# A change to a kernel

A Trainium2 kernel in raw Bass. Each change is traced through the code before it is run; then its result is given, and at the end why.

## The inputs

The reference program's inputs, by name, type and shape:

~~~text
x: float32 [4, 256, 128]
ctx_512: float32 [4, 1601, 64]
L0_attn_Wq: float32 [128, 256]
L0_attn_Wk: float32 [128, 256]
L0_attn_Wv: float32 [128, 256]
L0_attn_Wo: float32 [256, 128]
L0_xattn_Wk: float32 [128, 128]
L0_xattn_bk: float32 [128]
L0_xattn_Wq: float32 [128, 128]
L0_xattn_bq: float32 [128]
L0_xattn_Wv: float32 [128, 128]
L0_xattn_bv: float32 [128]
L0_xattn_Wck: float32 [64, 128]
L0_xattn_bck: float32 [128]
L0_xattn_Wcq: float32 [128, 128]
L0_xattn_bcq: float32 [128]
L0_xattn_Wcv: float32 [64, 128]
L0_xattn_bcv: float32 [128]
L0_xattn_Wp: float32 [128, 128]
L0_xattn_bp: float32 [128]
L0_ffn_gate_W: float32 [8, 128]
L0_ffn_W_gate: float32 [8, 512, 128]
L0_ffn_W_up: float32 [8, 512, 128]
L0_ffn_W_down: float32 [8, 128, 512]
L1_attn_w_qkv: float32 [3072, 128]
L1_attn_w_fproj: float32 [64, 32]
L1_attn_b_fproj: float32 [64]
L1_attn_w_out: float32 [128, 1024]
L1_attn_b_out: float32 [128]
L1_xattn_ln1_g: float32 [128]
L1_xattn_ln1_b: float32 [128]
L1_xattn_ln2_g: float32 [128]
L1_xattn_ln2_b: float32 [128]
L1_xattn_a1_wq: float32 [16, 128, 32]
L1_xattn_a1_wk: float32 [16, 128, 32]
L1_xattn_a1_wv: float32 [16, 128, 32]
L1_xattn_a1_li1_w: float32 [512, 128]
L1_xattn_a1_li1_b: float32 [128]
L1_xattn_a1_lnx_g: float32 [128]
L1_xattn_a1_lnx_b: float32 [128]
L1_xattn_a1_lny_g: float32 [128]
L1_xattn_a1_lny_b: float32 [128]
L1_xattn_a1_ln3_g: float32 [128]
L1_xattn_a1_ln3_b: float32 [128]
L1_xattn_a1_li2_w: float32 [128, 512]
L1_xattn_a1_li2_b: float32 [512]
L1_xattn_a1_li3_w: float32 [512, 128]
L1_xattn_a1_li3_b: float32 [128]
L1_xattn_a2_wq: float32 [16, 128, 32]
L1_xattn_a2_wk: float32 [16, 64, 32]
L1_xattn_a2_wv: float32 [16, 64, 32]
L1_xattn_a2_li1_w: float32 [512, 128]
L1_xattn_a2_li1_b: float32 [128]
L1_xattn_a2_lnx_g: float32 [128]
L1_xattn_a2_lnx_b: float32 [128]
L1_xattn_a2_lny_g: float32 [64]
L1_xattn_a2_lny_b: float32 [64]
L1_xattn_a2_ln3_g: float32 [128]
L1_xattn_a2_ln3_b: float32 [128]
L1_xattn_a2_li2_w: float32 [128, 512]
L1_xattn_a2_li2_b: float32 [512]
L1_xattn_a2_li3_w: float32 [512, 128]
L1_xattn_a2_li3_b: float32 [128]
L1_ffn_centroids: float32 [8, 128]
L1_ffn_ln_g: float32 [8, 128]
L1_ffn_ln_b: float32 [8, 128]
L1_ffn_w1: float32 [8, 512, 128]
L1_ffn_b1: float32 [8, 512]
L1_ffn_w2: float32 [8, 128, 512]
L1_ffn_b2: float32 [8, 128]
~~~

## The kernel

This version passes the check below. Parts that the changes do not touch are left out, as marked.

~~~python
import itertools
from contextlib import ExitStack
import numpy as np
import concourse.bass as bass
from concourse import mybir
F32 = mybir.dt.float32
BF16 = mybir.dt.bfloat16
ALU = mybir.AluOpType
ACT = mybir.ActivationFunctionType
AX = mybir.AxisListType
P = 128
B = 4
N = 256
# ... lines 14 to 16 left out
KT_CTX = -(-T_CTX // P)
# ... lines 18 to 37 left out
    def at(self, n):
        return n + self.base
    def passed(self, n):
        self.base += n
class K:
    def __init__(self):
        self.sems = {}
def columns(widths):
    at, n = {}, 0
    for name, w in widths:
        at[name] = (n, w)
# ... lines 49 to 56 left out
WX, WX_N = columns([(n, 512) for n in ("q", "k", "v", "li1", "li2", "li3")])
SECOND_HOME = {"q": "q", "li1": "k", "li2": "v", "li3": "li1"}
WC1, WC1_N = columns([("k", 512), ("v", 512)])
# ... lines 60 to 67 left out
def sub(tensor, table, name, rows=P):
    a, w = table[name]
    return tensor[0:rows, a:a + w]
# ... lines 71 to 78 left out
    k.ps = ctx.enter_context(nc.psum_tensor("ps", [P, 8, 512], F32))
    k.x = sb("x", [P, NT, C])
    k.xT = sb("xT", [P, NT * P])
# ... lines 82 to 86 left out
    k.ones = sb("ones", [P, P])
# ... lines 88 to 102 left out
        k.sems[name] = Sem(ctx, nc, name)
    sems = k.sems
    with nc.Block() as block:
        @block.sync
        def _(sp):
            for s in sems.values():
                sp.sem_inc(s.s, CREDIT)
            sp.dma_start(k.col[:, :], d["col"]).then_inc(sems["loaded"].s, 16)
            sp.dma_start(k.row[:, :], d["row"].broadcast_to([P, ROW_N])).then_inc(sems["loaded"].s, 16)
            sp.dma_start(k.x[:, :, :], d["x"].rearrange("(t p) c -> p t c", p=P)).then_inc(sems["loaded"].s, 16)
    with nc.Block() as block:
        @block.sync
        def _(sp):
            sp.wait_ge(sems["loaded"].s, sems["loaded"].at(48))
        @block.gpsimd
        def _(g):
            f = sems["filled"]
# ... lines 120 to 142 left out
    sems["filled"].passed(16)
def stage_norm(nc, k, src, dst, gain=None, shift=None):
    vec, act = k.sems["vec"], k.sems["act"]
# ... lines 146 to 171 left out
        def _(a):
            a.preload_act_table_set(EXP_LN)
            a.wait_ge(vec.s, vec.at(2))
            a.activation(k.ln_lg[:, :], k.ln_mv[:, :, 1], ACT.Ln, bias=k.eps[:, 0:1]).then_inc(act.s, 1)
            a.wait_ge(act.s, act.at(1))
            a.activation(k.ln_rs[:, :], k.ln_lg[:, :], ACT.Exp, scale=-0.5).then_inc(act.s, 1)
# ... lines 178 to 180 left out
    mm, read = k.sems["mm"], k.sems["read"]
    with nc.Block() as block:
        @block.tensor
        def _(pe):
            for t in range(NT):
                ins = pe.transpose(k.ps[:, t // 4, (t % 4) * P:(t % 4 + 1) * P], src[:, t, :], k.ident[:, :])
                if t % 4 == 3:
                    ins.then_inc(mm.s, 1)
        @block.vector
        def _(v):
            for half in range(2):
                v.wait_ge(mm.s, mm.at(half + 1))
                for dst, gain, shift in outs:
                    o = dst[:, half * 512:(half + 1) * 512]
                    if gain is None:
                        v.tensor_copy(o, k.ps[:, half, :]).then_inc(read.s, 1)
                    else:
                        v.tensor_scalar(o, k.ps[:, half, :], gain, shift, ALU.mult, ALU.add).then_inc(read.s, 1)
# ... lines 199 to 204 left out
        def _(sp):
            for dst, src in moves:
                sp.dma_start(dst, src).then_inc(loaded.s, 16)
            sp.wait_ge(loaded.s, loaded.at(16 * len(moves)))
# ... lines 209 to 212 left out
        def _(sp):
            for got, moves in loads:
                for dst, src in moves:
                    sp.dma_start(dst, src).then_inc(k.sems[got].s, 16)
# ... lines 217 to 219 left out
        def _(sp):
            sp.wait_ge(k.sems[got].s, k.sems[got].at(16 * count))
# ... lines 222 to 232 left out
        part = (Q_PART if which == "q" else K_PART)[self.passes]
        self.part = part
# ... lines 235 to 248 left out
    def store(self, sp, sem, row0, tile, col0, width):
        if self.thin:
            sp.dma_start(self.ap[:, bass.ds(row0, P), col0:col0 + width].rearrange("a r t -> r a t"),
                         tile[:, :, :]).then_inc(sem.s, 16)
            return
        for ps, slot, n, part, rep in self.moves:
            i = tile[:, part:part + 1, :].broadcast_to([P, n, width]) if rep else tile[:, part:part + n, :]
            sp.dma_start(self.ap[ps, bass.ds(row0, P), slot:slot + n, col0:col0 + width], i).then_inc(sem.s, 16)
# ... lines 257 to 280 left out
        for ps in range(self.passes):
# ... lines 282 to 287 left out
        self.G = P // self.DP
        self.NB = H // self.G
        self.ap = nc.dram_tensor(name, (B * self.NB, T, P), F32, kind="Internal").ap()
    def store(self, sp, sem, b, t0, n, tile):
        sp.dma_start(self.ap[bass.ds(b * self.NB, self.NB), t0:t0 + n, :].rearrange("k t c -> t k c"),
                     tile[0:n, :].rearrange("p (k c) -> p k c", c=P)).then_inc(sem.s, 16)
# ... lines 294 to 296 left out
    mm, read, act, vec, pool = (k.sems[n] for n in ("mm", "read", "act", "vec", "pool"))
    wrote = [k.sems["wrote%d" % n] for n in range(RING)]
    vwrote = [k.sems["vwrote%d" % n] for n in range(RING)]
    units = [(item, c) for item in heads for c in range(2)]
    U = len(units)
    NV = NT if values else 0
    stored = [0] * RING
    before = []
# ... lines 305 to 311 left out
        full = ctx.enter_context(nc.sbuf_tensor(name + "_full", [P, RING, 512], F32))
        rest = ctx.enter_context(nc.sbuf_tensor(name + "_rest", [P, RING, 512], F32))
        part = ctx.enter_context(nc.sbuf_tensor(name + "_part", [P, RING, 3, 512], BF16))
# ... lines 315 to 319 left out
                    def _(v):
                        v.memset(vt[:, :, :], 1.0)
# ... lines 322 to 369 left out
            def _(g):
                for u in range(U):
                    g.wait_ge(vec.s, vec.at(firsts(u)))
                    g.tensor_tensor(rest[:, u % RING, :], full[:, u % RING, :], part[:, u % RING, 0, :],
                                    ALU.subtract).then_inc(pool.s, 1)
# ... lines 375 to 399 left out
def stage_attention(nc, k, name, T, scale, mask, qs, ks, vals, out):
# ... lines 401 to 403 left out
    passes, R, G, DP = qs.passes, qs.R, vals.G, vals.DP
# ... lines 405 to 411 left out
    NS = BH // G
# ... lines 413 to 416 left out
        slots = [(qt, g, 1, c) for g in range(G) for qt in range(2) for c in range(4)]
# ... lines 418 to 421 left out
        slots = [(0, 0, G, 0), (1, 0, 2, 0), (1, 2, 2, 0)]
    else:
        slots = [(qt, g, 2, 0) for qt in range(2) for g in range(0, G, 2)]
    groups = [[kt] for kt in range(KT)] if G == 4 else [[0, 1]]
# ... lines 426 to 432 left out
     masked, vec, filled, divided, inverted) = (k.sems[n] for n in (
         "scores", "scores_read", "negmax", "shift_t", "shift_in", "st_ready", "exp_done", "probs_used",
         "out_read", "masked", "vec", "filled", "divided", "inverted"))
    ops = [k.sems["ops%d" % n] for n in range(NBUF)]
    arrived = [k.sems["values%d" % n] for n in range(2)]
    NDMA = 12 if paired else qs.loads + ks.loads
# ... lines 439 to 443 left out
    with ExitStack() as ctx:
        def sb(n, shape, dtype=F32):
            return ctx.enter_context(nc.sbuf_tensor(name + "_" + n, shape, dtype))
        TOP = 64 + KR if paired else SR + NSH
        qb = sb("qb", [TOP, NBUF, passes, GC, N], dt)
        kflat = sb("kb", [TOP, NBUF * passes * GC * T], dt)
        kb = kflat[:, :].rearrange("p (n a g t) -> p n a g t", n=NBUF, a=passes, g=GC)
        qz = sb("qz", [TOP, NBUF, GC, N], dt) if paired else None
        vs = sb("vs", [P, 2, KT, P])
        prob = sb("prob", [P, 2, 1024])
        pm = sb("pm", [P, 2, 2, G, P]) if mask == "after" else None
        mxp = sb("mxp", [P, 2 * G, 4]) if cross else None
        mx = sb("mx", [P, 2, 2 * G])
# ... lines 457 to 470 left out
        def tile_rows(kt):
            return TAIL if cross and kt == KT - 1 else P
# ... lines 473 to 779 left out
def stage_long(nc, k, name, scale, qs, ks, vals, spare, out):
    NS, G, KT, NBUF, SLOTS, EARLY = BH // 4, 4, KT_CTX, 4, 16, 3
    SR, KR, LOADS = 32, 50, 36
    (scores, scores_read, negmax, shift_t, shift_in, st_ready, exp_done, probs_used, out_read, spread_t, logged, inverted,
     divided, vec, filled, vfilled, widened) = (k.sems[n] for n in (
         "scores", "scores_read", "negmax", "shift_t", "shift_in", "st_ready", "exp_done", "probs_used", "out_read", "mm2",
         "act", "inverted", "divided", "vec", "filled", "vfilled", "pool"))
    ops = [k.sems["ops%d" % n] for n in range(NBUF)]
    def tile_rows(t):
        return TAIL if t == KT - 1 else P
    def issued(n):
        return min(NS * SLOTS, SLOTS + (n + EARLY) * SLOTS // KT)
    ring = [("shift", 0, 0)]
# ... lines 793 to 801 left out
    with ExitStack() as ctx:
        def sb(n, shape, dtype=F32):
            return ctx.enter_context(nc.sbuf_tensor(name + "_" + n, shape, dtype))
        qb = sb("qb", [64 + KR, NBUF, 2, N], BF16)
        qz = sb("qz", [64 + KR, NBUF, 2, N], BF16)
        kflat = sb("kb", [64 + KR, NBUF * 2 * T_CTX], BF16)
        kb = kflat[:, :].rearrange("p (n g t) -> p n g t", n=NBUF, g=2)
        vs = spare[:, 12 * N:12 * N + 2 * KT * P].rearrange("p (n t c) -> p n t c", n=2, t=KT)
        prob = spare[:, 0:12 * N].rearrange("p (n h c) -> p n h c", n=3, h=2)
        mxp = sb("mxp", [P, 2 * G, 4])
        mx = sb("mx", [P, 2 * G])
# ... lines 813 to 1010 left out
    mm2, vec = k.sems["mm2"], k.sems["vec"]
# ... lines 1012 to 1014 left out
        def _(g):
            if bias is not None:
                g.tensor_tensor(k.x[:, :, :], k.x[:, :, :], bias.unsqueeze(1).broadcast_to([P, NT, C]),
                                ALU.add).then_inc(k.sems["pool"].s, 1)
        @block.tensor
        def _(pe):
            for t in range(NT):
                todo = [(o, j) for o in terms for j in range(nb)]
                for n, (o, j) in enumerate(todo):
                    c0 = ((t // 2) * nb + j) * N + (t % 2) * P
                    ins = pe.matmul(k.ps[:, t // 4, (t % 4) * P:(t % 4 + 1) * P], o[:, c0:c0 + P],
                                    w[:, j * C:(j + 1) * C], start=(n == 0), stop=(n == len(todo) - 1))
                if t % 4 == 3:
                    ins.then_inc(mm2.s, 1)
        @block.vector
        def _(v):
            if bias is not None:
                v.wait_ge(k.sems["pool"].s, k.sems["pool"].at(1))
            for half in range(2):
                v.wait_ge(mm2.s, mm2.at(half + 1))
                xs = k.x[:, half * 4:half * 4 + 4, :].rearrange("p t c -> p (t c)")
                v.tensor_tensor(xs, k.ps[:, half, :], xs, ALU.add).then_inc(vec.s, 1)
# ... lines 1037 to 1041 left out
    mm, mm2, act, vec, turn, pool = (k.sems[n] for n in ("mm", "mm2", "act", "vec", "read", "pool"))
    units = [(which, j, c) for which in "qk" for j in range(8) for c in range(2)]
# ... lines 1044 to 1053 left out
            def _(pe):
                pe.matmul(k.ps[:, 7, 0:N], sub(wf, WF, "fp", 32), sub(wf, WF, "fourier", 32),
                          start=True, stop=True).then_inc(mm.s, 1)
            @block.scalar
            def _(a):
                a.wait_ge(mm.s, mm.at(1))
                a.activation(fenc[:, :], k.ps[:, 7, 0:N], ACT.Identity,
                             bias=sub(k.col, COL, "fp")).then_inc(act.s, 1)
# ... lines 1062 to 1121 left out
            def _(a):
                for n, (t, half) in enumerate(vunits):
                    a.wait_ge(mm2.s, mm2.at(n + 1))
                    a.activation(vv[:, t, half * 512:(half + 1) * 512], k.ps[:, 4 + n % 4, :],
                                 ACT.Copy).then_inc(act.s, 1)
# ... lines 1127 to 1132 left out
def stage_wide(nc, k, name, scale, q, kk, vv, spare, out):
    NS, D = B * 8, 64
    (scores, scores_read, negmax, shift_t, shift_in, st_ready, exp_done, probs_used, sums_used, out_read, logged, inverted,
     divided, added, vec) = (k.sems[n] for n in (
         "scores", "scores_read", "negmax", "shift_t", "shift_in", "st_ready", "exp_done", "probs_used", "mm2", "out_read",
         "act", "inverted", "divided", "pool", "vec"))
    with ExitStack() as ctx:
        def sb(n, shape, dtype=F32):
            return ctx.enter_context(nc.sbuf_tensor(name + "_" + n, shape, dtype))
        prob = spare[:, 2 * N:14 * N].rearrange("p (s h t n) -> p s h t n", s=3, h=2, t=2)
        both = spare[:, 14 * N:18 * N].rearrange("p (s h n) -> p s h n", s=2, h=2)
# ... lines 1144 to 1146 left out
        mx = sb("mx", [P, 2, 4])
# ... lines 1148 to 1151 left out
        def at(s):
            return s // 8, s % 8
        with nc.Block() as block:
            @block.gpsimd
            def _(g_):
                g_.memset(negm[:, :, :, :], 0.0)
            @block.vector
            def _(v):
                v.memset(onesb[:, :], 1.0)
            @block.scalar
            def _(a):
                a.preload_act_table_set(EXP_LN)
# ... lines 1164 to 1289 left out
def stage_project_resident(nc, k, units, vsrc, vw, vv):
    mm, act, vec = (k.sems[n] for n in ("mm", "act", "vec"))
# ... lines 1292 to 1295 left out
    with nc.Block() as block:
        @block.tensor
        def _(pe):
            for u, (kind, n) in enumerate(jobs):
# ... lines 1300 to 1302 left out
                if kind == "rows":
                    w, srcT, c, dst = units[n]
# ... lines 1305 to 1312 left out
        def _(a):
            for u in range(0, len(jobs), 2):
                a.wait_ge(mm.s, mm.at(u + 1))
                a.activation(place(u), k.ps[:, u % 8, :], ACT.Copy).then_inc(act.s, 1)
        @block.vector
        def _(v):
            for u in range(1, len(jobs), 2):
                v.wait_ge(mm.s, mm.at(u + 1))
                v.tensor_copy(place(u), k.ps[:, u % 8, :]).then_inc(vec.s, 1)
# ... lines 1322 to 1324 left out
def stage_narrow(nc, k, name, scale, q, kk, vv, out):
    NS, G, D = B * 4, 4, 32
    (scores, scores_read, negmax, shift_t, shift_in, st_ready, exp_done, probs_used, out_read, logged, inverted, divided,
     masked, vec) = (k.sems[n] for n in (
         "scores", "scores_read", "negmax", "shift_t", "shift_in", "st_ready", "exp_done", "probs_used", "out_read", "act",
         "inverted", "divided", "masked", "vec"))
    with ExitStack() as ctx:
        def sb(n, shape, dtype=F32):
            return ctx.enter_context(nc.sbuf_tensor(name + "_" + n, shape, dtype))
        prob = sb("prob", [P, 2, G, 2, N])
# ... lines 1335 to 1338 left out
        mx = sb("mx", [P, 2, G, 2])
# ... lines 1340 to 1345 left out
            def _(g_):
                g_.memset(negm[:, :, :, :, :], 0.0)
            @block.vector
            def _(v):
                v.memset(onesb[:, :], 1.0)
            @block.scalar
            def _(a):
                a.preload_act_table_set(EXP_LN)
        with nc.Block() as block:
            @block.tensor
            def _(pe):
# ... lines 1357 to 1386 left out
                def weigh(s):
# ... lines 1388 to 1395 left out
                    for g in range(G):
                        w = vv[:, 2 * b + 1, j * P + g * D:j * P + (g + 1) * D]
                        ins = pe.matmul(k.ps[head(g), 6, 0:P], w, prob[:, s % 2, g, 1, 0:P], start=False, stop=True,
                                        skip_group_check=True)
# ... lines 1400 to 1416 left out
            def _(v):
# ... lines 1418 to 1422 left out
                def split(s):
# ... lines 1424 to 1427 left out
                    high, low = negm[:, s % 2, :, :, 0], negm[:, s % 2, :, :, 1]
# ... lines 1429 to 1457 left out
            def _(a):
                def exponent(s):
# ... lines 1460 to 1462 left out
                    a.activation(prob[:, s % 2, :, :, :].rearrange("p g t n -> p g (t n)"), k.ps[:, 2:6, :], ACT.Exp,
                                 scale=scale).then_inc(exp_done.s, 1)
                def shift(s):
# ... lines 1466 to 1488 left out
class Turns:
    def __init__(self, groups, tiles):
        self.slots = {}
        self.max_at, self.made_at = {}, {}
        self.reads = []
        self.groups = groups
        for s in range(-2, groups):
            for p in range(STEPS):
# ... lines 1497 to 1509 stand in the diff
                        table = self.max_at if slot[0] == "max" else self.made_at
                        table[slot] = len(table)
        self.index = {slot: n for n, slot in enumerate(self.reads)}
    def bank(self, slot):
        return (0, 1, 7)[self.index[slot] % 3]
    def before(self, slot):
# ... lines 1516 to 1522 stand in the diff
    def __init__(self, nc, k, ctx, ctx_rows, cT):
        def sb(n, shape, dtype=F32):
            return ctx.enter_context(nc.sbuf_tensor("c1_" + n, shape, dtype))
        self.k, self.source, self.cT = k, ctx_rows, cT
        self.loaded, self.cleared, self.turned, self.kept, self.vec, self.act = (
            k.sems[n] for n in ("rows_in", "rows_cleared", "rows_turned", "rows_kept", "rows_vec", "rows_act"))
        self.rows = sb("rows", [P, B, KT_CTX, CC])
        self.square = sb("square", [P, KT_CTX, CC])
        self.both = sb("both", [P, 2, KT_CTX, 2 * CC])
        self.total, self.mean, self.var, self.lg, self.rs = (
            sb(n, [P, B, KT_CTX]) for n in ("total", "mean", "var", "lg", "rs"))
    def clear(self, g):
        g.memset(self.rows[:, :, KT_CTX - 1, :], 0.0).then_inc(self.cleared.s, 1)
# ... lines 1536 to 1545 left out
        rows, square = self.rows[:, b, :, :], self.square[:, :, :]
# ... lines 1547 to 1575 left out
    def turn(self, pe, part):
        i = part // 2
        pe.wait_ge(self.vec.s, self.vec.at(6 * B + 2 * (i + 1)))
        if part > 0:
            pe.wait_ge(self.kept.s, self.kept.at(2 * part))
# ... lines 1581 to 1585 left out
    def keep(self, v, n, gain, shift):
        i, q = divmod(n, 4)
        w = 512 if q < 3 else P
        c0 = i * KT_CTX * P + q * 512
        v.wait_ge(self.turned.s, self.turned.at(n + 1))
        v.tensor_scalar(self.cT[:, c0:c0 + w], self.k.ps[:, 6 + q % 2, 0:w], gain, shift,
                        ALU.mult, ALU.add).then_inc(self.kept.s, 1)
    def passed(self):
# ... lines 1594 to 1643 stand in the diff
        return TAIL if t == KT_CTX - 1 else P
    def tiles_of(p):
        return [t for t in (2 * p, 2 * p + 1) if t < KT_CTX]
    def sums_made(s, p):
        return s * len(ADDED) + sum(a <= p for a in ADDED)
    def batch(s):
        return s // 8 + 2 * (s % 2)
    def part(s):
        return s // 2 % 4
# ... lines 1653 to 1656 left out
    with ExitStack() as ctx:
        def sb(n, shape, dtype=F32):
            return ctx.enter_context(nc.sbuf_tensor(name + "_" + n, shape, dtype))
# ... lines 1660 to 1662 left out
        kb = sb("kb", [96, 2, G, T_CTX], BF16)
        qb = sb("qb", [96, 2, G, N], BF16)
        vs = sb("vs", [P, 3, KT_CTX, P])
        prob = sb("prob", [P, 3, G, 512])
        onesb = sb("onesb", [P, P], BF16)
        shiftT = sb("shiftT", [P, 2, N], BF16)
        negm = sb("negm", [P, 2, 2 * G, 32], BF16)
        mxp = sb("mxp", [P, 2 * G, 4])
# ... lines 1671 to 1676 stand in the diff
                g_.memset(negm[:, :, :, :], 0.0)
                g_.memset(onesb[:, :], 1.0)
            @block.scalar
            def _(a):
                a.preload_act_table_set(EXP_LN)
        with nc.Block() as block:
            @block.tensor
            def _(pe):
# ... lines 1685 to 1692 left out
                def ring(slot):
# ... lines 1694 to 1730 left out
                def transposed_scores(s, p):
                    n = s * STEPS + p
                    pe.wait_ge(exp_done.s, exp_done.at(n))
                    if p == 0:
                        pe.wait_ge(taken.s, taken.at(turns.made_at["key", s, 3] + 1))
                        pe.wait_ge(taken.s, taken.at(turns.made_at["shift", s, 0] + 1))
                    cols = slice(batch(s) * N, (batch(s) + 1) * N)
                    for t in tiles_of(p):
                        rows = tile_rows(t)
                        for g in range(G):
                            r = slice(32 * g, 32 * g + 32)
                            pe.matmul(k.ps[0:rows, 2 + g, (t % 2) * N:(t % 2 + 1) * N],
                                      k32[r, s % 4, t * P:t * P + rows], q[r, part(s), cols], start=True, stop=False)
                        for g in range(G):
                            r = slice(32 * g, 32 * g + 2)
# ... lines 1746 to 1752 stand in the diff
                        pe.wait_ge(taken.s, taken.at(turns.made_at["value", s, 3] + 1))
# ... lines 1754 to 1765 stand in the diff
                        for g in range(G):
# ... lines 1767 to 1785 stand in the diff
                        qt, g, c = n // 16, n // 4 % 4, n % 4
                        v.wait_ge(scores.s, scores.at(32 * s + n + 1))
                        v.tensor_reduce(mxp[:, qt * G + g, c:c + 1], k.ps[:, turns.bank(slot), 0:401], AX.X,
                                        ALU.max).then_inc(scores_read.s, 1)
                    v.wait_ge(scores_read.s, scores_read.at(32 * (s + 1)))
                    v.tensor_reduce(mx[:, :], mxp[:, :, :], AX.X, ALU.max).then_inc(vec.s, 1)
                    v.wait_ge(vec.s, vec.at(2 * s + 1))
# ... lines 1793 to 1799 stand in the diff
            @block.scalar
            def _(a):
                def exponent(s, p):
                    n = s * STEPS + p
                    a.wait_ge(st_ready.s, st_ready.at(n + 1))
                    if n > 2:
                        a.wait_ge(probs_used.s, probs_used.at(n - 2))
                        a.wait_ge(added.s, added.at(sums_made(*divmod(n - 3, STEPS))))
                    ts = tiles_of(p)
                    rows, w = tile_rows(ts[-1]), len(ts) * N
                    a.activation(prob[0:rows, n % 3, :, 0:w], k.ps[0:rows, 2:6, 0:w], ACT.Exp,
                                 scale=scale).then_inc(exp_done.s, 1)
                def take(slot):
                    kind, s, n = slot
                    a.wait_ge(made.s, made.at(turns.made_at[slot] + 1))
                    bank = k.ps[:, turns.bank(slot), :]
                    if kind == "key":
                        if n == 0 and s > 3:
                            a.wait_ge(split.s, split.at(2 * (s - 3)))
# ... lines 1819 to 1828 left out
                def results(s):
                    a.wait_ge(probs_used.s, probs_used.at((s + 1) * STEPS))
                    if s > 1:
                        a.wait_ge(divided.s, divided.at(s - 1))
                    a.activation(sums[:, s % 2, N:2 * N], k.ps[:, 6, N:2 * N], ACT.Ln).then_inc(logged.s, 1)
                    a.activation(sums[:, s % 2, 0:N], k.ps[:, 6, 0:N], ACT.Copy).then_inc(out_read.s, 1)
                    a.wait_ge(logged.s, logged.at(s + 1))
                    a.activation(inv[:, s % 2, :], sums[:, s % 2, N:2 * N], ACT.Exp, scale=-1.0).then_inc(inverted.s, 1)
                for s in range(-2, NS):
                    for p in range(STEPS):
                        if s >= 0:
# ... lines 1840 to 1848 stand in the diff
                def halves(s):
                    g_.wait_ge(taken.s, taken.at(turns.made_at["key", s, 3] + 1))
                    if s > 0:
                        g_.wait_ge(ops[(s - 1) % 2].s, ops[(s - 1) % 2].at(16 * NDMA * ((s - 1) // 2 + 1)))
                    g_.tensor_copy(kh[:, :], k32[:, s % 4, :]).then_inc(split.s, 1)
                    g_.wait_ge(split.s, split.at(2 * s + 1))
                    g_.tensor_tensor(kl[:, :], k32[:, s % 4, :], kh[:, :], ALU.subtract).then_inc(split.s, 1)
                def divide(s):
                    g_.wait_ge(inverted.s, inverted.at(s + 1))
                    g_.wait_ge(out_read.s, out_read.at(s + 1))
                    o = (batch(s) * 4 + part(s)) * N
                    g_.tensor_tensor(out[:, o:o + N], sums[:, s % 2, 0:N], inv[:, s % 2, :],
                                     ALU.mult).then_inc(divided.s, 1)
                def add(s, p):
                    n, m = s * STEPS + p, sums_made(s, p)
                    g_.wait_ge(exp_done.s, exp_done.at(n + 1))
                    if m > 2:
                        older, at = divmod(m - 3, len(ADDED))
                        g_.wait_ge(probs_used.s, probs_used.at(older * STEPS + ADDED[at] + 2))
                    g_.tensor_tensor(both[m % 2].rearrange("p (g n) -> p g n", g=G), prob[:, n % 3, :, 0:N], prob[:, n % 3, :, N:2 * N],
                                     ALU.add).then_inc(added.s, 1)
                for s in range(-2, NS):
                    for p in range(STEPS):
                        if s >= 0 and p in ADDED:
                            add(s, p)
                        if p == 1 and s > 0:
                            divide(s - 1)
                        if p == 2 and s + 2 < NS:
                            halves(s + 2)
# ... lines 1878 to 1902 stand in the diff
    widths = [401, 400, 400, 400]
    starts = [0, 401, 801, 1201]
    KU = HD // P * 4
    keys = [(b, j, c) for b in range(B) for j in range(HD // P) for c in range(4)]
    tiles = [(b, t) for b in range(B) for t in range(KT_CTX)]
    NK, NVT = len(keys), len(tiles)
# ... lines 1909 to 1912 left out
    kmm, vmm, act, vec, pool, read = (k.sems[n] for n in ("mm", "mm2", "act", "vec", "pool", "read"))
    wrote = [k.sems["wrote%d" % n] for n in range(RING)]
    ND = 16 * scratch.stores
    with ExitStack() as ctx:
        def sb(n, shape, dtype=F32):
            return ctx.enter_context(nc.sbuf_tensor(name + "_" + n, shape, dtype))
        rest = sb("rest", [P, RING, 401])
        part = sb("part", [P, RING, 3, 401], BF16)
# ... lines 1921 to 1974 left out
            def _(g):
                for n in range(NK):
                    W = widths[keys[n][2]]
                    g.wait_ge(act.s, act.at(seconds(n, NK)))
                    g.tensor_tensor(part[:, n % RING, 2, 0:W], rest[:, n % RING, 0:W], part[:, n % RING, 1, 0:W],
                                    ALU.subtract).then_inc(pool.s, 1)
# ... lines 1981 to 1986 left out
            def _(sp):
                for what, n in order:
                    if what == "k" and n >= 2:
                        put(sp, n - 2)
                for n in range(NK - 2, NK):
                    put(sp, n)
                for n in range(RING):
                    sp.wait_ge(wrote[n].s, wrote[n].at(NK // RING * ND))
# ... lines 1995 to 2003 left out
    mm, vec = k.sems["mm"], k.sems["vec"]
    with nc.Block() as block:
        @block.tensor
        def _(pe):
            for t in range(NT):
                ins = pe.matmul(k.ps[:, 0, t * E:(t + 1) * E], k.xT[:, t * P:(t + 1) * P], w, start=True, stop=True)
            ins.then_inc(mm.s, 1)
        @block.vector
        def _(v):
            v.wait_ge(mm.s, mm.at(1))
            v.tensor_scalar(dst[:, :, :].rearrange("p t e -> p (t e)"), k.ps[:, 0, 0:NT * E], scale, None,
                            ALU.mult).then_inc(vec.s, 1)
    mm.passed(1)
    vec.passed(1)
def stage_sinkhorn(nc, k, la):
    mm, vec, act = k.sems["mm"], k.sems["vec"], k.sems["act"]
    REST = SINK_ITERS - 1
    with ExitStack() as ctx:
        def sb(n, shape):
            return ctx.enter_context(nc.sbuf_tensor("sink_" + n, shape, F32))
# ... lines 2024 to 2102 left out
def stage_top(nc, k, name, score, weight, top, gains=None):
    vec = k.sems["vec"]
    with ExitStack() as ctx:
        def sb(n, shape):
            return ctx.enter_context(nc.sbuf_tensor(name + "_" + n, shape, F32))
# ... lines 2108 to 2138 left out
def stage_experts(nc, k, name, srcT, w_in, w_down, weight, gated, beside=None, gain=None, shift=None):
    mm, mm2, read, act, vec = (k.sems[n] for n in ("mm", "mm2", "read", "act", "vec"))
# ... lines 2141 to 2149 left out
    with ExitStack() as ctx:
        def sb(n, shape, dtype=F32):
            return ctx.enter_context(nc.sbuf_tensor(name + "_" + n, shape, dtype))
# ... lines 2153 to 2177 left out
                def _(g):
                    beside.clear(g)
# ... lines 2180 to 2280 left out
    mm, read = k.sems["mm"], k.sems["read"]
# ... lines 2282 to 2285 left out
            def _(pe):
                for t in range(NT):
                    ins = pe.transpose(k.ps[0:E, t // 4, (t % 4) * P:(t % 4 + 1) * P], weight[:, t, :], k.ident[:, :])
                ins.then_inc(mm.s, 1)
                pe.wait_ge(read.s, read.at(1))
                for t in range(NT):
                    ins = pe.matmul(k.ps[:, 2 + t // 4, (t % 4) * P:(t % 4 + 1) * P], wT[:, t * P:(t + 1) * P], b2,
                                    start=True, stop=True)
                ins.then_inc(mm.s, 1)
            @block.vector
            def _(v):
                v.wait_ge(mm.s, mm.at(1))
                v.tensor_copy(wT[:, :], k.ps[0:E, 0:2, :].rearrange("p a b -> p (a b)")).then_inc(read.s, 1)
                v.wait_ge(mm.s, mm.at(2))
                v.tensor_tensor(k.x[:, :, :].rearrange("p t c -> p (t c)"),
                                k.ps[:, 2:4, :].rearrange("p a b -> p (a b)"),
                                k.x[:, :, :].rearrange("p t c -> p (t c)"), ALU.add).then_inc(read.s, 1)
    mm.passed(2)
    read.passed(2)
def stage_mlp(nc, k, name, srcT, w2, b2, w3, bias):
    mm, mm2, act, vec = (k.sems[n] for n in ("mm", "mm2", "act", "vec"))
# ... lines 2307 to 2310 left out
            def _(g):
                g.tensor_tensor(k.x[:, :, :], k.x[:, :, :], bias.unsqueeze(1).broadcast_to([P, NT, C]), ALU.add)
            @block.tensor
            def _(pe):
                for u in range(2 * FB):
                    c, f = u // FB, u % FB
                    pe.wait_ge(act.s, act.at(u - 3))
                    pe.matmul(k.ps[:, u % 4, :], w2[:, f * P:(f + 1) * P], srcT[:, c * 512:(c + 1) * 512],
                              start=True, stop=True).then_inc(mm.s, 1)
            @block.scalar
            def _(a):
                for u in range(2 * FB):
                    c, f = u // FB, u % FB
                    a.wait_ge(mm.s, mm.at(u + 1))
                    a.activation(hid[:, f, c * 512:(c + 1) * 512], k.ps[:, u % 4, :], ACT.Gelu,
                                 bias=b2[:, f:f + 1]).then_inc(act.s, 1)
# ... lines 2327 to 2330 left out
            def _(pe):
                for t in range(NT):
                    for f in range(FB):
                        ins = pe.matmul(k.ps[:, t // 4, (t % 4) * P:(t % 4 + 1) * P], hid[:, f, t * P:(t + 1) * P],
                                        w3[:, f * C:(f + 1) * C], start=(f == 0), stop=(f == FB - 1))
                    if t % 4 == 3:
                        ins.then_inc(mm2.s, 1)
            @block.vector
            def _(v):
                for half in range(2):
                    v.wait_ge(mm2.s, mm2.at(half + 1))
                    xs = k.x[:, half * 4:half * 4 + 4, :].rearrange("p t c -> p (t c)")
                    v.tensor_tensor(xs, k.ps[:, half, :], xs, ALU.add).then_inc(vec.s, 1)
# ... lines 2344 to 2348 left out
        def _(g):
            if b is None:
                g.tensor_copy(dst[:, :, :], a[:, :, :])
            else:
                g.tensor_tensor(dst[:, :, :], a[:, :, :], b[:, :, :], ALU.add)
def stage_sigmoid_of_best(nc, k, logits, best, weight):
    vec, act = k.sems["vec"], k.sems["act"]
# ... lines 2356 to 2367 left out
        def _(a):
            a.wait_ge(vec.s, vec.at(1))
            a.activation(best[:, :], best[:, :], ACT.Exp, scale=-1.0).then_inc(act.s, 1)
    vec.passed(3)
    act.passed(1)
def decoder(nc, d, out):
    k = K()
    with ExitStack() as whole:
        def sb_in(ctx, name, shape, dtype=F32):
            return ctx.enter_context(nc.sbuf_tensor(name, shape, dtype))
# ... lines 2378 to 2383 left out
        wx = sb_in(whole, "wx", [P, WX_N])
        wc1 = sb_in(whole, "wc1", [P, WC1_N])
        cent = sb_in(whole, "cent", [P, E])
        cT1 = sb_in(whole, "cT1", [P, 2 * KT_CTX * P])
# ... lines 2388 to 2460 left out
        with ExitStack() as ctx:
# ... lines 2462 to 2468 left out
            for unit in ("a1", "a2"):
# ... lines 2470 to 2477 left out
                with ExitStack() as c2:
                    oo = sb_in(c2, unit + "o", [P, BH // 4 * N])
                    if unit == "a1":
# ... lines 2481 to 2485 left out
                        units = [(wx[:, a0 + j * P:a0 + (j + 1) * P], src, c, dst[:, j, :])
                                 for a0, src, dst in ((qa, k.xT, qs), (ka, yT, ks)) for j in range(4) for c in range(2)]
                        stage_project_resident(nc, k, units, yT, sub(wx, WX, "v"), vv)
                        stage_narrow(nc, k, "t" + unit, 32 ** -0.5, qs, ks, vv, oo)
                        stage_begin_load(nc, k, ("got_wx2", [(sub(wx, WX, SECOND_HOME[n]), sub(d["wa2"], WX, n))
                                                             for n in ("q", "li1", "li2")] + [(b2[:, :], d["b2"])]))
                    else:
                        q = sb_in(c2, "qxf", [P, 4, B * N])
# ... lines 2494 to 2501 stand in the diff
                stage_transpose(nc, k, z, [(k.xT, col(unit + "ln3_g"), col(unit + "ln3_b"))])
                stage_mlp(nc, k, "m" + unit, k.xT, sub(wx, WX, place["li2"]),
                          k.col[:, COL[unit + "li2_b"][0]:COL[unit + "li2_b"][0] + FB],
                          sub(wx, WX, place["li3"]), row(unit + "li3"))
# ... lines 2506 to 2523 left out
            def _(sp):
                o = k.sems["out"]
                sp.dma_start(out.rearrange("(t p) c -> p t c", p=P), k.x[:, :, :]).then_inc(o.s, 16)
                sp.wait_ge(o.s, o.at(16))
def layout(i):
    def pack(table, total, parts, rows=P):
# ... lines 2530 to 2556 left out
    wq, wk, wv = i["L1_attn_w_qkv"].reshape(3, H, hd, C)
# ... lines 2558 to 2563 left out
    for a in ("a1", "a2"):
# ... lines 2565 to 2567 left out
        wx = {}
# ... lines 2569 to 2591 left out
    rows = {n: i[v][None, :] for n, v in row.items()}
# ... lines 2593 to 2612 left out
~~~

## The check

Each version is built for the chip and then run in the instruction-level simulator with its race detector on. The run must end, and the outputs must be finite and agree with the reference within bounds. A version can fail by a data race, a semaphore race, a deadlock, NaN or inf, wrong values, a read of memory that it has not written, or a refusal by the build. The simulator fills memory that was never written with NaN and refuses most reads of bytes that still belong to an earlier tile.

## Change 1, to the kernel above

~~~diff
--- before.py
+++ after.py
@@ -1497,13 +1497,15 @@
                 late = []
                 if s % 2 == 0 and s + 2 < groups and p < 4:
                     late += [("key", s + 2, p), ("key", s + 3, p)]
-                if s % 2 == 1 and s + 1 < groups and p < 4:
+                if s == -2 and p >= 3:
+                    late += [("value", 0, p - 3), ("value", 1, p - 3)]
+                if s % 2 == 1 and 0 < s + 1 < groups and p < 4:
                     late += [("value", s + 1, p), ("value", s + 2, p)]
-                if 0 <= s + 1 < groups and p == STEPS - 1:
-                    late.append(("shift", s + 1, 0))
                 m = [("max", s + 1, n) for n in range(*MAX_AT[p])] if 0 <= s + 1 < groups else []
                 early, m = m[0:3], m[3:]
-                for when, some in ((0, early), (1, m + late)):
+                if 0 <= s + 1 < groups and p == STEPS - 1:
+                    m.append(("shift", s + 1, 0))
+                for when, some in ((0, early), (1, m), (2, late)):
                     self.slots[s, p, when] = some
                     for slot in some:
                         self.reads.append(slot)
@@ -1516,7 +1518,7 @@
         n = self.index[slot] - 3
         return self.reads[n] if n >= 0 else None
 STEPS = 7
-MAX_AT = ((0, 6), (6, 12), (12, 17), (17, 22), (22, 27), (27, 32), (32, 32))
+MAX_AT = ((0, 5), (5, 10), (10, 15), (15, 20), (20, 26), (26, 32), (32, 32))
 ADDED = (0, 1, 2, 4, 5)
 CHUNKS = ((0, 401), (401, 400), (801, 400), (1201, 400))
 class ContextRows:
@@ -1594,50 +1596,15 @@
         for s, n in ((self.loaded, 32 * B), (self.cleared, 1), (self.turned, 8), (self.kept, 8), (self.vec, 7 * B),
                      (self.act, 2)):
             s.passed(n)
-def stage_queries(nc, k, srcT, w, full, high_out, low_out):
-    mm, act, vec, stored = (k.sems[n] for n in ("mm", "act", "vec", "wrote0"))
-    units = [(j, c) for j in range(4) for c in range(2)]
-    with ExitStack() as ctx:
-        high, low = (ctx.enter_context(nc.sbuf_tensor("queries_" + n, [P, 4, B * N], BF16)) for n in ("high", "low"))
-        with nc.Block() as block:
-            @block.tensor
-            def _(pe):
-                for u, (j, c) in enumerate(units):
-                    pe.matmul(k.ps[:, u, :], w[:, j * P:(j + 1) * P], srcT[:, c * 512:(c + 1) * 512],
-                            start=True, stop=True).then_inc(mm.s, 1)
-            @block.scalar
-            def _(a):
-                for u, (j, c) in enumerate(units):
-                    a.wait_ge(mm.s, mm.at(u + 1))
-                    a.activation(full[:, j, c * 512:(c + 1) * 512], k.ps[:, u, :], ACT.Copy).then_inc(act.s, 1)
-            @block.vector
-            def _(v):
-                for u, (j, c) in enumerate(units):
-                    cols = slice(c * 512, (c + 1) * 512)
-                    v.wait_ge(act.s, act.at(u + 1))
-                    v.tensor_copy(high[:, j, cols], full[:, j, cols]).then_inc(vec.s, 1)
-                    v.wait_ge(vec.s, vec.at(2 * u + 1))
-                    v.tensor_tensor(low[:, j, cols], full[:, j, cols], high[:, j, cols], ALU.subtract).then_inc(vec.s, 1)
-            @block.sync
-            def _(sp):
-                for j in range(4):
-                    sp.wait_ge(vec.s, vec.at(4 * j + 4))
-                    sp.dma_start(high_out[:, j, :], high[:, j, :]).then_inc(stored.s, 16)
-                    sp.dma_start(low_out[:, j, :], low[:, j, :]).then_inc(stored.s, 16)
-                sp.wait_ge(stored.s, stored.at(128))
-    mm.passed(8)
-    act.passed(8)
-    vec.passed(16)
-    stored.passed(128)
-def stage_cross(nc, k, name, scale, cT, wk, wv, q, qh, ql, both, out):
+def stage_cross(nc, k, name, scale, cT, wk, wv, srcT, wq, q, qh, ql, both, out):
     NS = B * 4
     G = 4
     W = KT_CTX * P
     turns = Turns(NS, KT_CTX)
     (scores, scores_read, made, taken, negmax, st_ready, exp_done, probs_used, out_read, logged, inverted, divided,
-     split, vec, filled, added) = (k.sems[n] for n in (
+     split, vec, added, asked, copied, parted, stored) = (k.sems[n] for n in (
          "scores", "scores_read", "shift_t", "shift_in", "negmax", "st_ready", "exp_done", "probs_used", "out_read",
-         "act", "inverted", "divided", "pool", "vec", "filled", "added"))
+         "act", "inverted", "divided", "pool", "vec", "added", "mm", "mm2", "filled", "wrote0"))
     ops = [k.sems["ops%d" % n] for n in range(2)]
     NDMA = 24
     def tile_rows(t):
@@ -1671,6 +1638,9 @@
         mx = sb("mx", [P, 2 * G])
         sums = k.xT[:, :].rearrange("p (n c) -> p n c", n=2)
         inv = sb("inv", [P, 2, N])
+        high_q, low_q = (prob[:, n, :, :].rearrange("p g c -> p (g c)").bitcast(BF16).rearrange("p (j c) -> p j c", j=4)
+                         for n in range(2))
+        units = [(j, c) for j in range(4) for c in range(2)]
         with nc.Block() as block:
             @block.gpsimd
             def _(g_):
@@ -1746,7 +1716,7 @@
                             ins = pe.matmul(k.ps[0:rows, 2 + g, (t % 2) * N:(t % 2 + 1) * N],
                                             onesb[r, 0:rows], shiftT[r, s % 2, :], start=False, stop=True)
                     ins.then_inc(st_ready.s, 1)
-                def weigh(s, p):
+                def values(s, p):
                     n = s * STEPS + p
                     pe.wait_ge(exp_done.s, exp_done.at(n + 1))
                     if p == 0:
@@ -1754,12 +1724,23 @@
                         pe.wait_ge(out_read.s, out_read.at(s))
                     for t in tiles_of(p):
                         rows = tile_rows(t)
-                        for ones in (False,) if p in ADDED else (False, True):
+                        for g in range(G):
+                            ins = pe.matmul(k.ps[32 * g:32 * g + 32, 6, 0:N], vs[0:rows, s % 3, t, 32 * g:32 * g + 32],
+                                            prob[0:rows, n % 3, g, (t % 2) * N:(t % 2 + 1) * N],
+                                            start=(t == 0), stop=(t == KT_CTX - 1), skip_group_check=True)
+                    if p in ADDED and p - 1 not in ADDED:
+                        ins.then_inc(probs_used.s, 1)
+                def ones(s, p):
+                    n = s * STEPS + p
+                    if p in ADDED and p - 1 not in ADDED:
+                        return
+                    if p not in ADDED:
+                        for t in tiles_of(p):
+                            rows = tile_rows(t)
                             for g in range(G):
-                                w = k.ones[0:rows, 0:32] if ones else vs[0:rows, s % 3, t, 32 * g:32 * g + 32]
-                                o = k.ps[32 * g:32 * g + 32, 6, N * ones:N * ones + N]
-                                ins = pe.matmul(o, w, prob[0:rows, n % 3, g, (t % 2) * N:(t % 2 + 1) * N],
-                                                start=(t == 0 and not ones), stop=(t == KT_CTX - 1), skip_group_check=True)
+                                ins = pe.matmul(k.ps[32 * g:32 * g + 32, 6, N:2 * N], k.ones[0:rows, 0:32],
+                                                prob[0:rows, n % 3, g, (t % 2) * N:(t % 2 + 1) * N],
+                                                start=False, stop=(t == KT_CTX - 1), skip_group_check=True)
                     if p - 1 in ADDED:
                         m = sums_made(s, p - 1)
                         pe.wait_ge(added.s, added.at(m))
@@ -1767,19 +1748,39 @@
                             ins = pe.matmul(k.ps[32 * g:32 * g + 32, 6, N:2 * N], k.ones[:, 0:32], both[m % 2][:, g * N:(g + 1) * N],
                                             start=False, stop=False, skip_group_check=True)
                     ins.then_inc(probs_used.s, 1)
+                def queries():
+                    for u, (j, c) in enumerate(units):
+                        if u > 3:
+                            pe.wait_ge(copied.s, copied.at(u - 3))
+                        pe.matmul(k.ps[:, 2 + u % 4, :], wq[:, j * P:(j + 1) * P], srcT[:, c * 512:(c + 1) * 512],
+                                  start=True, stop=True).then_inc(asked.s, 1)
                 for s in range(-2, NS):
                     for p in range(STEPS):
+                        n = s * STEPS + p
                         if s >= 0:
                             transposed_scores(s, p)
                         for slot in turns.slots[s, p, 0]:
                             ring(slot)
-                        if s * STEPS + p > 0:
-                            weigh(*divmod(s * STEPS + p - 1, STEPS))
+                        if n > 0:
+                            values(*divmod(n - 1, STEPS))
                         for slot in turns.slots[s, p, 1]:
                             ring(slot)
-                weigh(NS - 1, STEPS - 1)
+                        if n > 0:
+                            ones(*divmod(n - 1, STEPS))
+                        for slot in turns.slots[s, p, 2]:
+                            ring(slot)
+                        if (s, p) == (-2, 2):
+                            queries()
+                values(NS - 1, STEPS - 1)
+                ones(NS - 1, STEPS - 1)
             @block.vector
             def _(v):
+                for u, (j, c) in enumerate(units):
+                    cols = slice(c * 512, (c + 1) * 512)
+                    v.wait_ge(copied.s, copied.at(u + 1))
+                    v.tensor_copy(high_q[:, j, cols], q[:, j, cols]).then_inc(parted.s, 1)
+                    v.wait_ge(parted.s, parted.at(2 * u + 1))
+                    v.tensor_tensor(low_q[:, j, cols], q[:, j, cols], high_q[:, j, cols], ALU.subtract).then_inc(parted.s, 1)
                 for s in range(NS):
                     for n in range(32):
                         slot = ("max", s, n)
@@ -1793,7 +1794,8 @@
                     if s > 1:
                         v.wait_ge(made.s, made.at(turns.made_at["shift", s - 2, 0] + 1))
                     high, low = negm[:, s % 2, :, 0], negm[:, s % 2, :, 1]
-                    v.tensor_scalar(high, mx[:, :], -1.0, None, ALU.mult).then_inc(vec.s, 1)
+                    v.scalar_tensor_tensor(out=high, in0=mx[:, :], scalar=-2.0, in1=mx[:, :],
+                                           op0=ALU.mult, op1=ALU.add).then_inc(vec.s, 1)
                     v.wait_ge(vec.s, vec.at(2 * s + 2))
                     v.scalar_tensor_tensor(out=low, in0=mx[:, :], scalar=-1.0, in1=high,
                                            op0=ALU.mult, op1=ALU.subtract).then_inc(negmax.s, 1)
@@ -1840,9 +1842,14 @@
                             exponent(s, p)
                         if s > 0 and p == 0:
                             results(s - 1)
-                        for slot in turns.slots[s, p, 1]:
+                        for slot in turns.slots[s, p, 1] + turns.slots[s, p, 2]:
                             if slot[0] != "max":
                                 take(slot)
+                        if (s, p) == (-2, 2):
+                            for u, (j, c) in enumerate(units):
+                                a.wait_ge(asked.s, asked.at(u + 1))
+                                a.activation(q[:, j, c * 512:(c + 1) * 512], k.ps[:, 2 + u % 4, :],
+                                             ACT.Copy).then_inc(copied.s, 1)
                 results(NS - 1)
             @block.gpsimd
             def _(g_):
@@ -1878,25 +1885,42 @@
                 divide(NS - 1)
             @block.sync
             def _(sp):
-                for s in range(NS):
-                    buf, cols = s % 2, slice(batch(s) * N, (batch(s) + 1) * N)
-                    if s > 1:
-                        sp.wait_ge(scores.s, scores.at(32 * (s - 1)))
+                def store(j):
+                    sp.wait_ge(parted.s, parted.at(4 * j + 4))
+                    sp.dma_start(qh[:, j, :], high_q[:, j, :]).then_inc(stored.s, 16)
+                    sp.dma_start(ql[:, j, :], low_q[:, j, :]).then_inc(stored.s, 16)
+                def queries(s):
+                    cols = slice(batch(s) * N, (batch(s) + 1) * N)
                     for q_part, n in ((qh, 0), (qh, 1), (ql, 2)):
                         for g in range(G):
-                            sp.dma_start(qb[32 * n:32 * n + 32, buf, g, :], q_part[32 * g:32 * g + 32, part(s), cols]).then_inc(
-                                ops[buf].s, 16)
+                            sp.dma_start(qb[32 * n:32 * n + 32, s % 2, g, :], q_part[32 * g:32 * g + 32, part(s), cols]).then_inc(
+                                ops[s % 2].s, 16)
+                def keys(s):
                     for k_part, n, count in ((kh, 0, 1), (kl, 1, 2), (kh, 2, 2)):
                         sp.wait_ge(split.s, split.at(2 * s + count))
                         for g in range(G):
-                            sp.dma_start(kb[32 * n:32 * n + 32, buf, g, :], k_part[32 * g:32 * g + 32, :]).then_inc(
-                                ops[buf].s, 16)
+                            sp.dma_start(kb[32 * n:32 * n + 32, s % 2, g, :], k_part[32 * g:32 * g + 32, :]).then_inc(
+                                ops[s % 2].s, 16)
+                store(0)
+                keys(0)
+                sp.wait_ge(stored.s, stored.at(32))
+                queries(0)
+                for j in range(1, 4):
+                    store(j)
+                queries(1)
+                keys(1)
+                sp.wait_ge(stored.s, stored.at(128))
+                for s in range(2, NS):
+                    sp.wait_ge(scores.s, scores.at(32 * (s - 1)))
+                    queries(s)
+                    keys(s)
                 for n in range(2):
                     sp.wait_ge(ops[n].s, ops[n].at(16 * NDMA * NS // 2))
     for s_, n_ in ((scores, 32 * NS), (scores_read, 32 * NS), (made, 9 * NS), (taken, 9 * NS), (negmax, NS),
                    (st_ready, STEPS * NS), (exp_done, STEPS * NS), (probs_used, STEPS * NS), (out_read, NS),
                    (logged, NS), (inverted, NS), (divided, NS), (added, len(ADDED) * NS), (split, 2 * NS), (vec, 2 * NS),
-                   (ops[0], 8 * NDMA * NS), (ops[1], 8 * NDMA * NS)):
+                   (ops[0], 8 * NDMA * NS), (ops[1], 8 * NDMA * NS),
+                   (asked, 8), (copied, 8), (parted, 16), (stored, 128)):
         s_.passed(n_)
 def stage_context(nc, k, name, wk, wv, kbias, vbias, scratch, vals, cT, pitch):
     D, HD = scratch.D, H * scratch.D
@@ -2494,8 +2518,8 @@
                         qh, ql = (nc.dram_tensor("qx" + n, (P, 4, B * N), BF16, kind="Internal").ap() for n in "hl")
                         stage_transpose(nc, k, z, [(k.xT, col(unit + "lnx_g"), col(unit + "lnx_b"))])
                         stage_end_load(nc, k, "got_wx2", 5)
-                        stage_queries(nc, k, k.xT, sub(wx, WX, "q"), q, qh, ql)
-                        stage_cross(nc, k, "ta2", 32 ** -0.5, cT1, sub(wc1, WC1, "k"), sub(wc1, WC1, "v"), q, qh, ql,
+                        stage_cross(nc, k, "ta2", 32 ** -0.5, cT1, sub(wc1, WC1, "k"), sub(wc1, WC1, "v"),
+                                    k.xT, sub(wx, WX, "q"), q, qh, ql,
                                     (z[:, :, :].rearrange("p t c -> p (t c)"), yT[:, :]), oo)
                     stage_output(nc, k, [oo], sub(wx, WX, place["li1"]), row(unit + "li1"))
                 stage_norm(nc, k, k.x, z)
~~~

### Trace

1. The diff in order.
 - `Turns`: value slots for groups 0 and 1 move to s=-2, p=3..6. The shift slot moves to the end of `m`. A third slot list, `late`, is added.
 - `MAX_AT`: new splits, still covering 0..32.
 - `stage_queries` is removed, along with its final `sp.wait_ge(stored.s, stored.at(128))`.
 - `stage_cross` signature and semaphores: `asked`=mm, `copied`=mm2, `parted`=filled, `stored`=wrote0.
 - `high_q`, `low_q`: BF16 views of `prob[:, 0]` and `prob[:, 1]`.
 - PE: `weigh` is split into `values` and `ones`. `queries()` writes banks 2..5 at (-2,2).
 - Vector: a loop splits q before the maxima, and `high` is now -2·mx+mx.
 - ACT: third slot list, and the copies into `q`.
 - SP: stores are interleaved with the operand loads.
 - `passed` counts and the call site.

2. Turns. At s=-2 the keys are late at p=0..3. The values (0,p-3),(1,p-3) come at p=3..6, so four of each. The condition `0 < s + 1` drops s=-1, so no slot is made twice. At s=1, p=0..3 gives values 2 and 3. The last odd s with s+1<16 is 13, giving 14 and 15. PE runs lists 0, 1, 2 with `ring`; ACT takes `slots[s, p, 1] + slots[s, p, 2]`, skipping maxima. List 0 holds only maxima, so both engines keep one order. `MAX_AT` runs 0,5,10,15,20,26,32, so all 32 maxima appear once. The shift stands at p=6, after the maxima. Closed.

3. `values`/`ones` counts. `ADDED` is 0,1,2,4,5. `values` increments `probs_used` at p=0 and p=4, and `ones` returns there. At p=1,2,5 `ones` does only the sum of p-1 and increments. At p=3 and p=6 it does its own tiles plus the sum, and increments. That is 7 per group, as `(probs_used, STEPS * NS)` has it. For p=0 the `start=(t == 0)` matmul in `values` comes before any `ones` matmul of that group, and the Trainium skill's PSUM page says such a write clears the bank's bits for its quadrants. Columns N:2N are therefore overwritten first and then accumulated. Closed.

4. Could the wait on `added` inside `ones` deadlock? For n=1 it needs `added` 1, which needs `exp_done` 1. That needs `st_ready` 1, given earlier on PE. For n=4, `exponent` waits `probs_used` 2, already incremented by `ones` for step 1, which PE runs at step 2. The ring slots between need Vector or ACT reads only. No cycle.

5. `queries()` on PE. u=0..3 fill banks 2..5, and u=4 waits `copied` 1. ACT copies unit 0 after its takes of (-2,2), whose rings PE issued earlier. The copies finish at u=7. Ring banks are 0, 1, 7, so nothing overlaps. `transposed_scores(0,0)` rewrites banks 2..5 after waiting for `taken` of the shift, which ACT does after the copies. `srcT` is `k.xT`, whose alias `sums` is written only from `results(0)`, much later. Closed.

6. Sizes of the views. `prob[:, n]` is 4·512 = 2048 fp32 = 4096 bf16, viewed as [4, 1024]. This equals [P, 4, B·N] with B·N = 1024. The Vector split of unit u waits `copied` u+1, then `parted` 2u+1 before the subtraction. 16 increments match `(parted, 16)`. The new `high` reads `mx` with an immediate scalar and writes SBUF, giving -mx. It stays one `vec` increment. Legal.

7. SP start-up. `store(0)` waits `parted` 4, meaning units 0 and 1, which are j=0, c=0,1. `keys(0)` waits `split`, from GpSimd `halves(0)`, which needs key takes only. `stored` 32 is met only by the two stores of j=0, since `store(1)` is issued after that wait. `queries(0)` and `queries(1)` read `part(0)=0` and `part(1)=1//2%4=0`, so j=0 alone. From s=2 `part` is 1, after `stored` 128. `ops[0]` gets 24·16=384 from group 0 before group 2 adds more, behind `scores.at(32)`. DRAM ordering and counts close.

8. The first overwrite of the views. Question: what orders the stores' SBUF reads before `prob` is written by the exponentials? `store(1)`, `store(2)`, `store(3)` read `high_q[:, j, :]` and `low_q[:, j, :]`, which are `prob[:, 0]` and `prob[:, 1]`. Their own completion count is `stored`, rising to 128, and the sole wait on it past 32 is SP's `sp.wait_ge(stored.s, stored.at(128))`, after `keys(1)` and before group 2.

9. `exponent(0,0)` writes `prob[0:rows, 0, :, 0:w]` with w=512, over all four g. Those are the bytes of `high_q` j=0..3. It waits `st_ready` 1; since n=0 the `n > 2` branch is skipped. `st_ready` 1 comes from `transposed_scores(0,0)`, which waits `taken` for key (0,3) and shift 0. The shift follows `negmax` of group 0, which follows the 32 maxima of group 0. Those maxima need `qb`/`kb` buffer 0, filled by `queries(0)` and `keys(0)`.

10. Both are issued on SP ahead of `store(1)`:
 - `queries(0)`
 - `for j in range(1, 4):` / `store(j)`
So this chain does not even order the issue of `store(1..3)`. Vector does finish its split before its first maximum, so the writes of `high_q` precede the exponential. But that shows only that `parted` reached 16, not that SP's DMAs read the data.

11. Could another path help? Maxima of group 1 first appear in `slots[0,0,0]`, after `transposed_scores(0,0)` on PE, too late for `exponent(0,0)`. Even for n=1 they rest on loads from `queries(1)` and `keys(1)`, and the skill's DMA page states that completion is not FIFO per issuing engine and that only the completion semaphore orders. The ring waits are in left-out lines, but `stored` is a name new to this function, so unchanged lines do not use it for these stores. GpSimd's `halves(1)` waits only `ops[0]`. No path exists.

12. The result is a DMA read of `prob[:, 0]` bytes (j=1..3) against an ACT write, unordered; likewise `low_q` against `exponent(0,1)`. By timing, 32 score blocks lie between, so the stores would probably have finished and the values be right. The fault is missing ordering, not certain corruption.

13. Remaining places. `passed` includes 8, 8, 16 and 128, matching the increments. The removal of the name `filled` matters only if left-out lines use it; the old `passed` list did not advance it, so nothing printed shows a use.

14. Weighing: counts, banks and deadlock checks close. The one open fault is the reuse of `prob` while stores 1..3 have no completion wait before the first exponentials. The forecast is a data race report in `stage_cross`; a pass would need a detector that judges only by simulated overlap.

Verdict before the run: it fails with a data race (chance of passing: 20 in 100).

### Result

The version failed with a data race.

~~~text
RaceCondition: Single-core race (core 0)
WRITE(ta2_prob) without proper synchronization with prior op READ(ta2_prob) that updates wrote0 to 448, but this WRITE only waited on wrote0 >= 432. The prior op is SDMA packets on HWDGE queue of SP (qSPDynamicHW) engines 0,1,2,3,4,5,6,7,8,9,10,11,12,13,14,15 (#850 on engine 0).
Prior Instruction I-23514 :  SP DMACopy wait:S[filled]>=49 out=[dt.bfloat16@qxh_set+1024:[[4096, 128], [1, 1024]]] in=[dt.bfloat16@ta2_prob_set+1024:[[12288, 128], [1, 1024]]] queue=qSPDynamicHW mode=Copy oob_is_err=True cce_op=AluOpType.bypass single_packet=False ant_dge_precooked=True  update:S[wrote0]+=16
Current Instruction I-22312 : ACT Activation wait:S[st_ready]>=545 out=[dt.float32@ta2_prob_set:[[6144, 128], [1, 2048]]] in=[dt.float32@ps_set+1024:[[4096, 128], [1, 2048]], 0, 0.1767766952966369, 0] func=ActivationFunctionType.Exp  update:S[exp_done]++1
~~~

## Trying a fix

Steps 8 to 12 found it. The READ is the `high_q` store of `j=1` (`filled` at(8) = 49), raising `wrote0` to at(48) = 448. `exponent(0, 0)` (`st_ready` 545) inherits only at(32) = 432 through `queries(0)`. ACT needs `stored` 128, covering `low_q` too.

~~~diff
--- before.py
+++ after.py
@@ -1804,4 +1804,6 @@
                 def exponent(s, p):
                     n = s * STEPS + p
+                    if n == 0:
+                        a.wait_ge(stored.s, stored.at(128))
                     a.wait_ge(st_ready.s, st_ready.at(n + 1))
                     if n > 2:
~~~

At 128 all eight stores have completed, so neither `exponent(0, 0)` nor `exponent(0, 1)` can overwrite bytes still being read. The stores need only `parted` up to 16 and `keys(0)`, none of which needs an exponential, so the wait adds no cycle. It adds no increment or space. A second fault past the first exponential, in the new slot order or in left-out ring waits, is the remaining risk; the printed counts close, so a pass is likely. Chance of passing: 85 in 100.

The patched version passed the check.

The run confirms that the missing wait was the fault: ACT now has `stored` at 128 before its first exponential. It says nothing of each `prob` slot separately, and the patched version was not run on a chip. The patch cures the fault. Its count also makes `exponent(0, 0)` wait for the `low_q` stores, whose bytes `exponent(0, 1)` is the first to overwrite; the shared semaphore cannot count the `high_q` stores alone. The forecast's "need only `parted` up to 16 and `keys(0)`" leaves out SP's `sp.wait_ge(stored.s, stored.at(32))`, which is harmless.

## Why change 1 failed

The deciding rule is on the Trainium skill's DMA page: only the full count of its completion semaphore tells that a transfer is done, its reads of the source included. Short of that, the reads of a transfer on SP's queue, as here, are known to be over only where a later transfer in the same rings is known to have completed. Before `exponent(0, 0)` neither holds, since `queries(0)` and `keys(0)` are issued ahead of `store(1)`. Before the change, `stage_queries` kept `high` and `low` in tensors of their own and ended on a wait for all eight stores, so no later stage could reach those bytes early.

On a chip. The same hole is there; a late store would send exponentials to `qh`. How often is not run.

The trace in hindsight. The forecast was right, and for the real cause: steps 8 to 11, above all step 8's "the sole wait on it past 32 is SP's".

False details. Step 7, "From s=2 `part` is 1": `s // 2 % 4` is 1 at s=2 and 3, but 2 at s=4. Step 10's list under "issued on SP ahead of `store(1)`" includes the `store(j)` loop itself; the two ahead that bear on the chain are `keys(0)` and `queries(0)`. Step 11, "`halves(1)` waits only `ops[0]`": it also waits `taken` for key (1, 3) and `split.at(3)`. Step 4, "need Vector or ACT reads only", is too narrow: the maxima of group 1 also rest on the loads of `queries(1)` and `keys(1)`, as step 11 itself says. Step 11, at "Even for n=1", rejects the loads of `queries(1)` and `keys(1)` because completion is not FIFO, and step 12 then calls the `low_q` pair unordered. That does not follow: within one ring a later packet's write comes after an earlier packet's read, and these loads follow the stores on SP's queue. None touches the finding.

The result settles step 12's first pair and step 14's doubt about the detector. The `low_q` pair stays open: the message names only `high_q`, no run tested the pair alone, and the waits in `ring` that would tie the maxima of group 1, and after them `transposed_scores(0, 1)`, to those loads are left out. Steps 4 and 11 leaned on `ring`, whose body is left out; the patched version's pass supports step 4's claim that nothing deadlocks.

To carry over. When a change places a staging buffer inside a tensor that a later stage overwrites and drops the closing wait of the old block, check that each first overwrite of its bytes is ordered after the reads of every DMA that takes them from the buffer. A wait, direct or through a chain, on the full completion count of those DMAs gives that order; so does one on later DMAs that use every ring the reads used, behind them.
